# A change to a kernel

A Trainium2 kernel in raw Bass. Each change is traced through the code before it is run; then its result is given, and at the end why.

## The inputs

From the reference program:

~~~python
kernel_name = 'mk_flamingo_gated_d1_seqx_r4_3ad7b4'
~~~

The reference program's inputs, by name, type and shape:

~~~text
x: float32 [32, 100, 256]
ctx_1024: float32 [32, 361, 256]
mask_BxSxS2_bf1: bool [32, 100, 361]
g_xattn: float32 [1]
g_ffn: float32 [1]
L0_xattn_Wq: float32 [256, 256]
L0_xattn_bq: float32 [256]
L0_xattn_Wk: float32 [256, 256]
L0_xattn_bk: float32 [256]
L0_xattn_Wv: float32 [256, 256]
L0_xattn_bv: float32 [256]
L0_xattn_Wo: float32 [256, 256]
L0_xattn_bo: float32 [256]
L0_ffn_q_w: float32 [1024, 256]
L0_ffn_k_w: float32 [1024, 256]
L0_ffn_v_w: float32 [64, 256, 128]
L0_ffn_o_w: float32 [64, 128, 256]
L0_ffn_sel_v_w: float32 [64, 256]
L0_ffn_sel_o_w: float32 [64, 256]
L0_ffn_route_scale: float32 [1]
~~~

## The kernel

This version passes the check below. Parts that the changes do not touch are left out, as marked.

~~~python
from contextlib import ExitStack
import concourse.bass as bass
from concourse import mybir
F32 = mybir.dt.float32
F16 = mybir.dt.float16
U8 = mybir.dt.uint8
ALU = mybir.AluOpType
ACT = mybir.ActivationFunctionType
AX = mybir.AxisListType.X
NB, SQ, SK, D = 32, 100, 361, 256
T = NB * SQ
P = 128
NT = T // P
DC = D // P
# ... lines 15 to 22 left out
H, E, PD = 8, 8, 128
HE = H * E
WS = 64.0
EPS = 1e-5
BIG = 3.4028234663852886e38
# ... lines 28 to 36 left out
        self.n, self.par, self.half = n, par, half
# ... lines 38 to 41 left out
def fixed(n):
    return Batch(n, n % 2, n // 2)
# ... lines 44 to 55 left out
def later(b, n):
    if isinstance(b.n, int) and b.n + n >= NB:
        return None
    for _ in range(n):
        b = b.next()
    return b
class Store:
    def __init__(self, nc, ctx):
        self.nc, self.ctx = nc, ctx
    def sbuf(self, name, shape, dt=F32):
        return self.ctx.enter_context(self.nc.sbuf_tensor(name, shape, dt))
    def psum(self, name, shape):
        return self.ctx.enter_context(self.nc.psum_tensor(name, shape, F32))
    def sem(self, name):
        return self.ctx.enter_context(self.nc.semaphore(name))
    def sems(self, name, n):
        return [self.sem(f"{name}_{i}") for i in range(n)]
# ... lines 73 to 79 stand in the diff
    dve.wait_ge(s_step, base + 3)
    dve.tensor_tensor(half[:, :], half[:, :], var, ALU.mult).then_inc(s_step, 1)
    dve.wait_ge(s_step, base + 4)
    dve.tensor_scalar(half[:, :], half[:, :], -0.5, 1.5, ALU.mult, ALU.add).then_inc(s_step, 1)
    dve.wait_ge(s_step, base + 5)
    dve.tensor_tensor(rstd[:, :], rstd[:, :], half[:, :], ALU.mult).then_inc(s_step, 1)
    dve.wait_ge(s_step, base + 6)
def stage_queries(nc, k, sems, cross, x, g_xattn, g_ffn, wq_t, bq, ctx_t, weights, biases, q_parts):
    with ExitStack() as ctx:
        m, held = Store(nc, ctx), Store(nc, sems)
# ... lines 90 to 95 left out
        mv = m.sbuf("q_mv", [P, NT, 2])
        std, rstd, half = (m.sbuf(n, [P, NT]) for n in ("q_std", "q_rstd", "q_half"))
# ... lines 98 to 101 left out
        s_x = held.sems("q_s_x", 5)
        s_w = held.sem("q_s_w")
        s_id = held.sem("q_s_id")
        s_cw, s_cx = held.sem("q_s_cw"), held.sems("q_s_cx", 2)
        s_zero, s_chi, s_clo = (held.sem(f"q_s_{n}") for n in ("zero", "chi", "clo"))
        s_g, s_tanh = held.sem("q_s_g"), held.sem("q_s_tanh")
        s_st, s_mv, s_step, s_std = (held.sem(f"q_s_{n}") for n in ("st", "mv", "step", "std"))
        s_xn, s_t, s_xnt, s_q, s_hi, s_lo = (
            held.sem(f"q_s_{n}") for n in ("xn", "t", "xnt", "q", "hi", "lo"))
        s_out = held.sems("q_s_out", 4)
        def sync(sp, between):
# ... lines 113 to 120 left out
            for i, w in enumerate(weights):
                sp.dma_start(cross.w[:, i, :, :], w.rearrange("(c p) e -> p c e", p=P)).then_inc(s_cw, 16)
            bk, bv, bo = biases
            sp.dma_start(cross.bkc[:, :], bk).then_inc(s_cw, 16)
            sp.dma_start(cross.bvc[:, :], bv).then_inc(s_cw, 16)
            sp.dma_start(cross.bor[:, :], bo.rearrange("(a n) -> a n", a=1)).then_inc(s_cw, 16)
# ... lines 127 to 129 left out
            for g in range(4):
                between(g)
                cut = slice(g * T // 4, (g + 1) * T // 4)
                sp.wait_ge(s_hi, DC * NC // 4 * (g + 1))
                sp.dma_start(q_parts[0, :, cut].rearrange("(c p) t -> p c t", p=P),
                             qhi[:, :, cut]).then_inc(s_out[g], 16)
                sp.wait_ge(s_lo, DC * NC // 4 * (g + 1))
                sp.dma_start(q_parts[1, :, cut].rearrange("(c p) t -> p c t", p=P),
                             qlo[:, :, cut]).then_inc(s_out[g], 16)
        def gpsimd(pool):
            pool.memset(k.ident[:, :], 0.0).then_inc(s_id, 1)
            pool.wait_ge(s_id, 1)
            pool.affine_select(out=k.ident[:, :], in_=k.ident[:, :], compare_op=ALU.not_equal,
                               fill=1.0, base=0, pattern=[[-1, P]],
                               channel_multiplier=1).then_inc(s_id, 1)
            pool.memset(cross.qst[:, :, :, :], 0.0).then_inc(s_zero, 1)
            pool.memset(cross.vz[:, :, :, :, :, :], 0.0).then_inc(s_zero, 1)
            pool.memset(cross.ex[:, :, :], 0.0).then_inc(s_zero, 1)
            pool.wait_ge(s_cw, 96)
            pool.tensor_scalar(cross.bkc[:, :], cross.bkc[:, :], WS, None, ALU.mult).then_inc(s_zero, 1)
            for i in range(2):
                pool.tensor_scalar(cross.whi[:, i, :, :], cross.w[:, i, :, :], WS, None,
                                   ALU.mult).then_inc(s_chi, 1)
                pool.wait_ge(s_chi, 2 * i + 1)
                pool.tensor_scalar(cross.w[:, i, :, :], cross.w[:, i, :, :], WS, None,
                                   ALU.mult).then_inc(s_chi, 1)
                pool.wait_ge(s_chi, 2 * i + 2)
                pool.tensor_tensor(cross.wlo[:, i, :, :], cross.w[:, i, :, :], cross.whi[:, i, :, :],
                                   ALU.subtract).then_inc(s_clo, 1)
            for b in range(2):
                pool.wait_ge(s_cx[b], 16)
                pool.tensor_copy(cross.ctxh[:, b, :, :], cross.ctxb[:, b, :, :]).then_inc(s_chi, 1)
                pool.wait_ge(s_chi, 5 + b)
                pool.tensor_tensor(cross.ctxl[:, b, :, :], cross.ctxb[:, b, :, :],
                                   cross.ctxh[:, b, :, :], ALU.subtract).then_inc(s_clo, 1)
        def vector(dve, between):
            for t in range(NT):
                if t % 5 == 0:
                    dve.wait_ge(s_x[t // 5], 16)
                dve.bn_stats(st[:, t, :], xt[:, t, :]).then_inc(s_st, 1)
            dve.wait_ge(s_st, NT)
            for t in range(NT):
                dve.bn_aggr(mv[:, t, :], st[:, t, :]).then_inc(s_mv, 1)
            dve.wait_ge(s_mv, NT)
            rstd_steps(dve, mv, std, rstd, half, s_step, s_std, 0)
            def normalize(t, par):
                at_least(dve, s_t, t - 1)
                dve.tensor_scalar(xn[:, par, :], xt[:, t, :], mv[:, t, 0:1], rstd[:, t:t + 1],
                                  ALU.subtract, ALU.mult).then_inc(s_xn, 1)
            for t in range(NT):
                normalize(t, t % 2)
            dve.wait_ge(s_w, 32)
            for n in range(DC * NC):
                c, w = n % DC, n // DC
                dve.wait_ge(s_hi, n + 1)
                dve.scalar_tensor_tensor(
                    out=qlo[:, c, w * NW:(w + 1) * NW], in0=pq[:, n % 4, 0:NW],
                    scalar=bqc[:, c:c + 1], in1=qhi[:, c, w * NW:(w + 1) * NW],
                    op0=ALU.add, op1=ALU.subtract).then_inc(s_lo, 1)
                between(n)
        def scalar(act, between):
            act.wait_ge(s_g, 32)
            act.activation(k.tanh_g[:, :], k.tanh_g[:, :], ACT.Tanh).then_inc(s_tanh, 1)
            act.wait_ge(s_step, 1)
            act.activation(std[:, :], mv[:, :, 1], ACT.Sqrt).then_inc(s_std, 1)
            for t in range(NT):
                act.wait_ge(s_t, t + 1)
                act.activation(xnt[:, :, t * P:(t + 1) * P],
                               pt[:, t % 2, 0:DC * P].rearrange("p (c n) -> p c n", c=DC),
                               ACT.Copy).then_inc(s_xnt, 1)
            act.wait_ge(s_w, 32)
            for n in range(DC * NC):
                c, w = n % DC, n // DC
                act.wait_ge(s_q, n + 1)
                act.activation(qhi[:, c, w * NW:(w + 1) * NW], pq[:, n % 4, 0:NW],
                               ACT.Identity, bias=bqc[:, c:c + 1]).then_inc(s_hi, 1)
                between(n)
        def tensor(pe, between):
            pe.wait_ge(s_id, 2)
            for t in range(NT):
                pe.wait_ge(s_xn, t + 1)
                at_least(pe, s_xnt, t - 1)
                for c in range(DC):
                    last = pe.transpose(pt[:, t % 2, c * P:(c + 1) * P],
                                        xn[:, t % 2, c * P:(c + 1) * P], k.ident[:, :])
                last.then_inc(s_t, 1)
            pe.wait_ge(s_w, 32)
            pe.wait_ge(s_xnt, NT)
            for n in range(DC * NC):
                c, w = n % DC, n // DC
                at_least(pe, s_lo, n - 3)
                for kc in range(DC):
                    last = pe.matmul(pq[:, n % 4, 0:NW], wq[:, kc, c * P:(c + 1) * P],
                                     xnt[:, kc, w * NW:(w + 1) * NW],
                                     start=kc == 0, stop=kc == DC - 1)
                last.then_inc(s_q, 1)
                between(n)
        programs = Programs()
        programs.sync, programs.gpsimd = sync, gpsimd
        programs.vector, programs.scalar, programs.tensor = vector, scalar, tensor
        programs.s_weights, programs.s_split, programs.s_tanh = s_cw, s_clo, s_tanh
        programs.s_zero, programs.s_normalized, programs.s_stored = s_zero, s_xn, s_out
        return programs
def stage_cross(nc, k, sems, queries, cross, x, ctx_t, mask, q_parts, k_parts, big, mv, x1):
# ... lines 234 to 242 left out
    with ExitStack() as ctx:
# ... lines 244 to 271 left out
        s_ctx, s_kwh, s_kwl, s_kst, s_qst, s_mask, s_x, s_st = (
            held.sems(f"c_s_{n}", 2) for n in ("ctx", "kwh", "kwl", "kst", "qst", "mask", "x", "st"))
# ... lines 274 to 278 left out
        s_bn, s_mv, s_kept = (held.sem(f"c_s_{n}") for n in ("bn", "mv", "kept"))
        s_ch, s_cl = held.sem("c_s_ch"), held.sem("c_s_cl")
        s_rd, s_rdx, s_r, s_rt, s_an, s_o, s_x1 = (
# ... lines 282 to 292 left out
        def sync_programs(sp):
# ... lines 294 to 312 left out
            def stack_keys(b):
                for part, done, src, landed in ((0, s_khi, khi, s_kwh), (1, s_klo, klo, s_kwl)):
                    sp.wait_ge(done, DC * (b.n + 1))
# ... lines 316 to 318 left out
                for part, landed in enumerate((s_kwh, s_kwl)):
                    sp.wait_ge(landed[b.par], 16 * (b.half + 1))
# ... lines 321 to 326 left out
            def store(b):
                sp.wait_ge(s_x1, b.n + 1)
                sp.dma_start(x1[bass.ds(b.n * SQ, SQ), :], x1b[:, b.n, :]).then_inc(s_st[b.par], 16)
            def start(g):
                if g == 0:
                    for par in range(2):
                        sp.sem_inc(s_ctx[par], 16)
                    sp.wait_ge(queries.s_normalized, NT)
# ... lines 335 to 337 left out
                elif g == 1:
                    sp.wait_ge(queries.s_zero, 1)
                    sp.wait_ge(queries.s_stored[0], 32)
                    load_queries(fixed(0))
                elif g == 2:
                    stack_keys(fixed(1))
# ... lines 344 to 352 left out
                if not is_first(b):
                    store(b.before())
            def rest():
                for g in range(4):
# ... lines 357 to 365 stand in the diff
                at_least(pool, s_v, KC * (b.n - 1))
                pass_wait(pool, s_pass_pool)
                pool.tensor_copy(ctxh[:, b.par, :, :], ctxb[:, b.par, :, :]).then_inc(s_ch, 1)
                pool.wait_ge(s_ch, b.n + 1)
                pool.tensor_tensor(ctxl[:, b.par, :, :], ctxb[:, b.par, :, :], ctxh[:, b.par, :, :],
                                   ALU.subtract).then_inc(s_cl, 1)
            pool.wait_ge(queries.s_split, 4)
            pool.sem_inc(s_ch, 2)
            pool.sem_inc(s_cl, 2)
            def widen_mask(b):
                pool.wait_ge(s_mask[b.par], 16 * (b.half + 1))
                at_least(pool, s_sm, XH * (b.n - 1))
                pass_wait(pool, s_pass_pool)
                pool.tensor_scalar(mbias[:, b.par, :], mraw[:, b.par, :], BIG, -BIG,
                                   ALU.mult, ALU.add).then_inc(s_mb, 1)
            def bias_x(b):
                pool.wait_ge(s_x[b.par], 16 * (b.half + 1))
# ... lines 383 to 395 left out
        def vector_programs(dve):
            def bias_values():
                dve.memset(ones[:, :], 1.0).then_inc(s_one, 1)
                dve.wait_ge(s_one, 1)
                dve.wait_ge(queries.s_weights, 96)
                for c in range(DC):
                    dve.tensor_scalar(bvb[:, c, :], ones[:, :], bvc[:, c:c + 1], None,
                                      ALU.mult).then_inc(s_bvb, 1)
            def key_lo(b, c):
                dve.wait_ge(s_khi, DC * b.n + c + 1)
                at_least(dve, s_kwl[b.par], 16 * b.half)
                dve.scalar_tensor_tensor(out=klo[:, b.par, c, :], in0=p_p[:, c, 0:SK],
                                         scalar=bkc[:, c:c + 1], in1=khi[:, b.par, c, :],
                                         op0=ALU.add, op1=ALU.subtract).then_inc(s_klo, 1)
            def masked(b, h):
# ... lines 411 to 415 left out
                dve.tensor_tensor_reduce(
                    out=sm[:, h % 4, :], in0=p_s[0:SQ, h % 2, 0:SK], in1=mbias[:, b.par, :],
                    scale=-0.25 / WS, scalar=BIG, op0=ALU.add, op1=ALU.min,
# ... lines 419 to 432 left out
            def normalize(b):
                dve.wait_ge(s_pv, XH * (b.n + 1))
                dve.wait_ge(s_rt, b.n + 1)
                at_least(dve, s_o, b.n)
                dve.tensor_tensor(an[:, :], p_a[:, b.par, 0:DC * SQ], rt[:, :], ALU.mult).then_inc(s_an, 1)
            def residual(b):
                dve.wait_ge(s_o, b.n + 1)
                dve.wait_ge(s_xb, b.n + 1)
                dve.scalar_tensor_tensor(out=x1b[:, b.n, :], in0=p_a[0:SQ, b.par, 0:D],
                                         scalar=k.tanh_g[0:SQ, 0:1], in1=xbias[:, b.par, :],
                                         op0=ALU.mult, op1=ALU.add).then_inc(s_x1, 1)
            def moments(b):
                dve.wait_ge(s_x1, b.n + 1)
                at_least(dve, s_mv, b.n)
                pass_wait(dve, s_pass_dve)
                dve.bn_stats(st[:, :], x1b[:, b.n, :]).then_inc(s_bn, 1)
            def mean_var(b):
                dve.wait_ge(s_bn, b.n + 1)
                at_least(dve, s_kept, b.n)
                pass_wait(dve, s_pass_dve)
                dve.bn_aggr(smv[:, :], st[:, :]).then_inc(s_mv, 1)
            def keep(b):
                dve.wait_ge(s_mv, b.n + 1)
                dve.tensor_copy(mv[0:SQ, b.n, :], smv[:, :]).then_inc(s_kept, 1)
            def start(n):
# ... lines 458 to 462 left out
                elif n == 6:
                    dve.wait_ge(s_bo, 1)
                    dve.wait_ge(queries.s_tanh, 1)
                    dve.tensor_scalar(tgbo[:, :], p_p[:, 0, 0:D], k.tanh_g[:, 0:1], None,
                                      ALU.mult).then_inc(s_tg, 1)
            def body(b):
                for i in range(XH):
# ... lines 470 to 477 left out
                    if i == 7 and not is_first(b):
                        normalize(b.before())
                    if i == 11 and not is_first(b):
                        residual(b.before())
                    if i == 12 and not is_first(b):
                        moments(b.before())
                    if i == 13 and not is_first(b):
                        mean_var(b.before())
                    if i == 14 and not is_first(b):
                        keep(b.before())
            def rest():
                batches(dve, body)
                last = fixed(NB - 1)
# ... lines 491 to 502 stand in the diff
                at_least(act, s_kwh[b.par], 16 * b.half)
                act.activation(khi[:, b.par, c, :], p_p[:, c, 0:SK], ACT.Identity,
                               bias=bkc[:, c:c + 1]).then_inc(s_khi, 1)
            def values(b, c):
# ... lines 507 to 510 left out
                act.activation(vz[0:rows, b.par, c, :, 0:3:2, :],
                               p_p[0:rows, c % 2, 0:D].rearrange("p (j a d) -> p j a d", a=2, d=XD),
                               ACT.Copy, scale=1.0 / WS).then_inc(s_vz, 1)
# ... lines 514 to 521 left out
            def copy_rt(b):
                act.wait_ge(s_r, b.n + 1)
                at_least(act, s_an, b.n)
                act.activation(rt[:, :], p_a[:, b.par, RT:RT + DC * SQ], ACT.Copy).then_inc(s_rt, 1)
            def start(n):
# ... lines 527 to 529 left out
                elif n == 1:
                    act.wait_ge(queries.s_zero, 2)
# ... lines 532 to 556 left out
            def rest():
                act.wait_ge(queries.s_zero, 3)
                batches(act, body)
                last = fixed(NB - 1)
                for i in range(XH, XH + LAG_E):
                    lagging(last, i, LAG_E, copy_ext)
                copy_rt(last)
            return start, rest
        def tensor_programs(pe):
# ... lines 566 to 589 left out
            def scores(b, h):
                if h == 0:
                    pe.wait_ge(s_kst[b.par], 128 * (b.half + 1))
                    pe.wait_ge(s_qst[b.par], 128 * (b.half + 1))
# ... lines 594 to 633 left out
            def project(b, c):
                if c == 0:
                    pe.wait_ge(s_an, b.n + 1)
                last = pe.matmul(p_a[0:SQ, b.par, 0:D], an[:, c * SQ:(c + 1) * SQ], wo[:, c, :],
                                 start=c == 0, stop=c == DC - 1)
                if c == DC - 1:
                    last.then_inc(s_o, 1)
            def project_all(b):
                for c in range(DC):
                    project(b, c)
            def start(n):
# ... lines 645 to 653 left out
                elif n == 5:
                    pe.wait_ge(s_bvb, DC)
                    pe.wait_ge(s_klo, 2 * DC)
                    pe.wait_ge(queries.s_weights, 96)
# ... lines 658 to 676 left out
            def rest():
                pe.wait_ge(s_tg, 1)
                batches(pe, body)
                last = fixed(NB - 1)
                for i in range(XH, XH + LAG_A):
# ... lines 682 to 723 stand in the diff
        prob = big[:, 0:T].rearrange("p (g e) -> p g e", e=E)
        pick2 = big[:, T:2 * T].rearrange("p (g e) -> p g e", e=E)
# ... lines 726 to 734 stand in the diff
        VW = 2 * E * PD
        vw = m.sbuf("e_vw", [P, H // 2 * 2 * DC * VW], F16)
        vhalf = vw[:, :].rearrange("p (i w c n) -> p i w c n", i=H // 2, w=2, n=VW)
        xhi, xlo = (m.sbuf(f"e_x{n}", [P, DC, T], F16) for n in ("hi", "lo"))
        out = m.sbuf("e_out", [P, 2 * T])
        qko = out[:, :].rearrange("p (u t) -> p u t", u=2)
        vout = out[:, :].rearrange("p (t a d) -> p t a d", a=2, d=PD)
        xn = out[0:SQ, 0:4 * D].rearrange("p (b d) -> p b d", d=D)
        acc = m.sbuf("e_acc", [P, 2, 2, PD])
        dsum = m.sbuf("e_dsum", [P, 2, PD])
# ... lines 745 to 750 stand in the diff
        s_vst = held.sems("e_s_vst", 5)
        s_sel, s_rs, s_wq, s_wk = (held.sem(f"e_s_{n}") for n in ("sel", "rs", "wq", "wk"))
        s_vw, s_qo = held.sems("e_s_vw", 2), held.sems("e_s_qo", 2)
        s_ord, s_step, s_std, s_xnp = (held.sem(f"e_s_{n}") for n in ("ord", "step", "std", "xnp"))
        s_whi, s_wlo, s_xn, s_t, s_xhi, s_xlo, s_l, s_p, s_g = (
            held.sem(f"e_s_{n}") for n in ("whi", "wlo", "xn", "tr", "xhi", "xlo", "l", "p", "g"))
        s_qk, s_qe, s_vhi, s_vlo, s_vp = (held.sem(f"e_s_{n}") for n in ("qk", "qe", "vhi", "vlo", "vp"))
# ... lines 758 to 760 left out
        def normalize(eng, b):
            return eng.tensor_scalar(xn[:, b % 4, :], x1t[:, b, :], mv[0:SQ, b, 0:1], rstd[:, b:b + 1],
                                     ALU.subtract, ALU.mult)
        def logit_tiles(t, lag=0):
            old = lambda t: (t - 1) * SQ // P if 1 <= t < NB else NT if t >= NB else 0
            return range(old(t - lag - 1), old(t - lag))
        def turned(t):
            return (p_t[:, t % 4, 0:DC * SQ].rearrange("p (c n) -> p c n", c=DC),
                    slice(t * SQ, (t + 1) * SQ))
# ... lines 770 to 779 stand in the diff
            with sp.Fori(0, H) as i:
                for u in range(2):
                    sp.wait_ge(s_qe, QF + NC * (2 * i + u + 1))
                    sp.dma_start(qk_out[2 * i + u, :, :], qko[:, u, :]).then_inc(s_qo[u], 16)
            for u in range(2):
                sp.wait_ge(s_qo[u], 16 * (H + 1))
            sp.wait_ge(s_vlo, H)
        def sync_values(sp):
            def store(i, g):
                sp.wait_ge(s_vo, 50 * i + 10 * (g + 1) + 2)
                sp.dma_start(
                    v_out[640 * g:640 * g + 640, bass.ds(i * 2 * PD, 2 * PD)].rearrange(
                        "(t p) n -> p t n", p=P),
                    vout[:, 5 * g:5 * g + 5, :, :].rearrange("p t a d -> p t (a d)")
                ).then_inc(s_vst[g], 16)
            with sp.Fori(0, H // 2 - 1) as i:
                for g in range(5):
                    store(i, g)
            for g in range(5):
                sp.wait_ge(s_vst[g], 16 * 2)
            return lambda g: store(H // 2 - 1, g)
        def gpsimd(pool):
            for g in range(5):
                pool.sem_inc(s_vst[g], 16)
            pool.sem_inc(s_ts, 2)
            pool.sem_inc(s_vo, 2)
# ... lines 806 to 812 stand in the diff
                if h < 2:
                    pool.wait_ge(s_wlo, 2 + h)
                else:
                    pool.wait_ge(s_vlo, h - 1)
                pool.dma_start(wst[:, h % 2, :, :],
                             v_t[:, h * E * PD:(h + 1) * E * PD].rearrange("(c p) n -> p c n", p=P)
# ... lines 819 to 840 left out
                        unit(i, g, t, 1)
            def last_pair(t):
                if t % 5 == 0:
                    pool.wait_ge(s_vst[t // 5], 16 * (H // 2))
# ... lines 845 to 853 stand in the diff
                dve.tensor_tensor(xlo[:, :, tok], bank, xhi[:, :, tok], ALU.subtract).then_inc(s_xlo, 1)
            for t in range(NB):
                if t % 4 < 3:
                    at_least(dve, s_t, t - 3)
                    normalize(dve, t).then_inc(s_xn, 1)
# ... lines 859 to 868 stand in the diff
                dve.wait_ge(s_whi, 2 + w)
                dve.scalar_tensor_tensor(
                    out=qklo[:, :, w * H * PD:(w + 1) * H * PD], in0=wst[:, w, :, :], scalar=WS,
                    in1=qkhi[:, :, w * H * PD:(w + 1) * H * PD],
                    op0=ALU.mult, op1=ALU.subtract).then_inc(s_wlo, 1)
# ... lines 874 to 906 left out
            for h in range(H):
                cut = slice(h % 2 * E * PD, (h % 2 + 1) * E * PD)
                vhi, vlo = (vhalf[:, h // 2, w, :, cut] for w in range(2))
                dve.wait_ge(s_vw[h % 2], 16 * (h // 2 + 1))
                dve.tensor_scalar(vhi, wst[:, h % 2, :, :], WS, None, ALU.mult).then_inc(s_vhi, 1)
                dve.wait_ge(s_vhi, h + 1)
                dve.scalar_tensor_tensor(out=vlo, in0=wst[:, h % 2, :, :], scalar=WS,
                                         in1=vhi, op0=ALU.mult, op1=ALU.subtract).then_inc(s_vlo, 1)
            go = k.gates[:, :].rearrange("p (t a n) -> p t a n", a=2, n=HE)[:, :, 1, :]
            dve.tensor_scalar(go, go, k.tanh_g[:, 1:2], None, ALU.mult).then_inc(s_go, 1)
            def unit(i, t, hh):
                n = 50 * i + 2 * t + hh
                for e in range(4):
                    gate = k.gates[:, bass.ds(t * P + 2 * E * i + E * hh + e, 1)]
                    chain = s_even if e % 2 == 0 else s_odd
                    if e < 2:
# ... lines 923 to 925 left out
                        dve.tensor_scalar(acc[:, hh, e, :], p_v[:, hh, 0, e * PD:(e + 1) * PD], gate,
                                          None, ALU.mult).then_inc(chain, 1)
                    else:
                        dve.wait_ge(chain, 2 * n + 1)
                        last = dve.scalar_tensor_tensor(
                            out=acc[:, hh, e % 2, :], in0=p_v[:, hh, 0, e * PD:(e + 1) * PD],
                            scalar=gate, in1=acc[:, hh, e % 2, :], op0=ALU.mult, op1=ALU.add)
# ... lines 933 to 940 left out
                    unit(i, t, 0)
                    unit(i, t, 1)
            def last_pair(t):
                unit(H // 2 - 1, t, 0)
# ... lines 945 to 954 stand in the diff
                               scale=1.0 / WS).then_inc(s_p, 1)
            for t in range(NB):
# ... lines 957 to 964 stand in the diff
                    cut = slice(part * H * PD // PARTS, (part + 1) * H * PD // PARTS)
                    last = act.activation(qkhi[:, :, w * H * PD:(w + 1) * H * PD][:, :, cut],
                                          wst[:, w, :, cut], ACT.Copy, scale=WS)
                    if part == PARTS - 1:
                        last.then_inc(s_whi, 1)
            for n in (*logit_tiles(NB - 1), *logit_tiles(NB)):
                probabilities(n)
            act.sem_inc(s_qe, QF)
            with act.Fori(0, H) as i:
                for u in range(2):
                    act.wait_ge(s_qo[u], 16 * i + 16)
                    for c in range(NC):
                        act.wait_ge(s_qk, NC * (2 * i + u) + c + 1)
                        act.activation(qko[:, u, c * NW:(c + 1) * NW], p_q[:, c % QF, 0:NW],
                                       ACT.Copy).then_inc(s_qe, 1)
            act.sem_inc(s_av, 8)
            def unit(i, t, hh):
# ... lines 982 to 984 left out
                for e in range(4):
                    gate = k.gates[:, bass.ds(t * P + 2 * E * i + E * hh + 4 + e, 1)]
                    act.activation(tmp[:, hh, e, :], p_v[:, hh, 1, e * PD:(e + 1) * PD], ACT.Copy,
                                   scale=gate).then_inc(s_av, 1)
            with act.Fori(0, H // 2 - 1) as i:
                with act.Fori(0, NT) as t:
                    unit(i, t, 0)
                    unit(i, t, 1)
            def last_pair(t):
# ... lines 994 to 1003 stand in the diff
                for n, (c, a, b) in enumerate((c, a, b) for c in range(DC)
                                              for a, b in ((xhi, shi), (xhi, slo), (xlo, shi))):
                    last = pe.matmul(p_q[:, t % QF, 0:P], a[:, c, tok], b[:, c, :],
                                     start=n == 0, stop=n == 3 * DC - 1)
                last.then_inc(s_l, 1)
            for t in range(NB):
# ... lines 1010 to 1012 left out
                    pe.wait_ge(s_xnp, t // 4 + 1)
                at_least(pe, s_xlo, t - 3)
                for c in range(DC):
# ... lines 1016 to 1021 stand in the diff
                logits(n)
            pe.wait_ge(s_p, NT)
            for part in range(2):
                pe.wait_ge(s_wlo, 2 + part)
                with pe.Fori(part * H, (part + 1) * H) as u:
                    for w in range(NC):
                        pe.wait_ge(s_qe, NC * u + w + 1)
                        tok = slice(w * NW, (w + 1) * NW)
# ... lines 1030 to 1036 left out
            def unit(i, t, hh):
                n = 50 * i + 2 * t + hh
                for half in range(2):
# ... lines 1040 to 1043 left out
                    col = 2 * DC * VW * i + E * PD * hh + half * 512
                    for j, (c, a, w) in enumerate((c, a, w) for c in range(DC)
                                                  for a, w in ((xhi, 0), (xhi, 1), (xlo, 0))):
                        last = pe.matmul(p_v[:, hh, half, :], a[:, c, bass.ds(t * P, P)],
                                         vw[:, bass.ds(col + (w * DC + c) * VW, 512)],
# ... lines 1049 to 1052 left out
                    unit(i, t, 0)
                    unit(i, t, 1)
            def last_pair(t):
                unit(H // 2 - 1, t, 0)
# ... lines 1057 to 1063 stand in the diff
        return programs
def stage_attention_out(nc, k, sems, experts, x1, qk, v, o_w, y):
    SCALE = PD ** -0.5 / WS ** 2
    GB = 4
    GC = GB * SQ
    NGR = NB // GB
# ... lines 1070 to 1076 left out
    PIECE = E * D // PIECES
    class Tile:
        def __init__(self, h, j, place, last=False):
# ... lines 1080 to 1094 left out
    def heads(eng, group, tile, piece, rest, end=lambda x: None):
# ... lines 1096 to 1124 left out
    with ExitStack() as ctx:
        m, held = Store(nc, ctx), Store(nc, sems)
# ... lines 1127 to 1139 left out
        s_q, s_k, s_v = (held.sems(f"a_s_{n}", 2) for n in ("q", "k", "v"))
        s_s, s_mx, s_mxs, s_ex, s_rs, s_n, s_t, s_ext, s_c, s_hi, s_lo = (
            held.sem(f"a_s_{n}") for n in ("s", "mx", "mxs", "ex", "rs", "n", "t", "ext", "c", "hi", "lo"))
        s_x, s_y, s_w, s_whi, s_wlo = (held.sem(f"o_s_{n}") for n in ("x", "y", "w", "whi", "wlo"))
# ... lines 1144 to 1150 left out
        def load_qk(sp, b):
# ... lines 1152 to 1154 left out
            sp.dma_start(qb[:, b.par, :], qk[h, :, tok]).then_inc(s_q[b.par], 16)
            sp.dma_start(kb[:, b.par, :], qk[h + H, :, tok]).then_inc(s_k[b.par], 16)
# ... lines 1157 to 1159 left out
        def sync_first(sp):
            load_qk(sp, fixed(0))
            load_qk(sp, fixed(1))
            for jj in range(PIECES):
                load_piece(sp, 0, jj)
# ... lines 1165 to 1217 left out
        def gpsimd(pool, last_pair):
            def normalize(b):
                pool.wait_ge(s_rs, b.n + 1)
                rows = ex[:, b.par, :].rearrange("p (i s) -> p i s", i=GB)
                pool.tensor_tensor(rows, rows, rsum[:, b.par, :].unsqueeze(2).broadcast_to([SQ, GB, SQ]),
                                   ALU.mult).then_inc(s_n, 1)
            def tile(h, buf, x):
                pool.wait_ge(s_side, DVE_AHEAD + x.dve + len(DVE_PAIRS[x.place]))
                for r in range(len(ACT_PAIRS[x.place])):
                    for j in range(2):
                        n = 2 * (x.act + r) + j
                        pool.wait_ge(s_av, 2 * ACT_AHEAD + n + 1)
                        pool.wait_ge(s_pool, POOL_AHEAD + n)
                        pass_wait(pool, s_pass_pool)
                        pool.tensor_tensor(side[:, x.t, :], side[:, x.t, :],
                                           tmp[:, slot(x, r), j, :], ALU.add).then_inc(s_pool, 1)
            def group(b, tiles):
                for i, one in enumerate(tiles):
                    one()
                    if i == 0:
                        normalize(b)
                if not tiles:
                    normalize(b)
            CLEARED = TT * (NGR - 1)
            def beside(t):
                last_pair(t)
                if t % TT == 1 and t < CLEARED:
                    pool.memset(side[:, t - 1:t - 1 + TT, :], 0.0).then_inc(s_clear, 1)
            first_head(pool, group, beside)
            pool.memset(side[:, CLEARED:NT, :], 0.0).then_inc(s_pool, POOL_AHEAD)
            heads(pool, group, tile, lambda h, buf, jj: None, lambda: None)
        def vector(dve, last_pair):
# ... lines 1250 to 1294 left out
            def piece(h, buf, jj):
                dve.wait_ge(s_whi, PIECES * h + jj + 1)
                cut = bass.ds(jj * PIECE, PIECE)
# ... lines 1298 to 1304 left out
            def rest():
                b = fixed(NB * H // GB - 1)
                copy_ext(b)
                low(b, place(b))
# ... lines 1309 to 1314 left out
        def scalar(act, last_pair):
            act.sem_inc(s_av, 2 * ACT_AHEAD)
            def exps(b):
# ... lines 1318 to 1320 left out
                for i in range(GB):
                    cut = slice(i * SQ, (i + 1) * SQ)
# ... lines 1323 to 1326 left out
            def high(b, col):
                act.wait_ge(s_c, b.n + 1)
                act.activation(chi[:, col], p_c[:, 0:GC], ACT.Copy).then_inc(s_hi, 1)
            def tile(h, buf, x):
                for r, q in enumerate(ACT_PAIRS[x.place]):
# ... lines 1332 to 1335 left out
                    for j in range(2):
                        gate = k.gates[:, bass.ds(x.t * P + HE + h * E + 2 * q + j, 1)]
                        act.activation(tmp[:, slot(x, r), j, :], p_y[:, q, j, :], ACT.Copy,
                                       scale=gate).then_inc(s_av, 1)
# ... lines 1340 to 1347 left out
            def piece(h, buf, jj):
                act.wait_ge(s_w, 16 * (PIECES if isinstance(h, int) and h == 0 else PIECES * h + jj + 1))
                cut = bass.ds(jj * PIECE, PIECE)
                act.activation(whi[:, buf, cut], wst[:, cut], ACT.Copy, scale=WS).then_inc(s_whi, 1)
            first_head(act, group, last_pair, piece)
            act.wait_ge(s_g, 1)
            def rest():
                b = fixed(NB * H // GB - 1)
                high(b, place(b))
            heads(act, group, tile, piece, rest)
        def tensor(pe, last_pair):
            def scores(b):
                pe.wait_ge(s_q[b.par], 16 * (b.half + 1))
                pe.wait_ge(s_k[b.par], 16 * (b.half + 1))
                at_least(pe, s_ex, b.n - 1)
                for i in range(GB):
                    cut = slice(i * SQ, (i + 1) * SQ)
# ... lines 1365 to 1367 left out
            def turn(b):
                pe.wait_ge(s_n, b.n + 1)
                at_least(pe, s_ext, b.n)
                for i in range(GB):
                    cut = slice(i * SQ, (i + 1) * SQ)
                    last = pe.transpose(p_t[0:SQ, cut], ex[:, b.par, cut], k.ident[0:SQ, 0:SQ])
                last.then_inc(s_t, 1)
            def attend(b):
                pe.wait_ge(s_v[b.par], 16 * (b.half + 1))
                pe.wait_ge(s_ext, b.n + 1)
                at_least(pe, s_lo, b.n)
                for i in range(GB):
                    cut = slice(i * SQ, (i + 1) * SQ)
                    last = pe.matmul(p_c[:, cut], vb[:, b.par, i, :], ext[:, cut], start=True, stop=True)
                last.then_inc(s_c, 1)
            def tile(h, buf, x):
                if x.place == 0:
                    pe.wait_ge(s_wlo, PIECES * (h + 1))
# ... lines 1386 to 1389 left out
                for q in range(4):
# ... lines 1391 to 1396 left out
                    cut = slice(2 * D * q, 2 * D * (q + 1))
# ... lines 1398 to 1412 left out
            def rest():
                b = fixed(NB * H // GB - 1)
                turn(b)
                attend(b)
            first_head(pe, group, last_pair)
            pe.wait_ge(experts.s_gated_dve, 2 + NT * H)
            pe.wait_ge(experts.s_gated_act, 8 + 4 * NT * H)
            heads(pe, group, tile, lambda h, buf, jj: None, rest)
        programs = Programs()
# ... lines 1422 to 1446 stand in the diff
    k = Constants()
    m = Store(nc, ctx)
    k.ident = m.sbuf("ident", [P, P])
    k.tanh_g = m.sbuf("tanh_g", [P, 2])
    k.gates = m.sbuf("gates", [P, NT * 2 * HE])
    return k
def cross_inputs(nc, ctx):
# ... lines 1454 to 1458 left out
    c.whi, c.wlo = (m.sbuf(f"c_w{n}", [P, 2, DC, D], F16) for n in ("hi", "lo"))
    c.ctxb = m.sbuf("c_ctx", [P, 2, DC, SK])
    c.ctxh, c.ctxl = (m.sbuf(f"c_ctx{n}", [P, 2, DC, SK], F16) for n in ("hi", "lo"))
# ... lines 1462 to 1465 left out
def flamingo(nc, x, ctx_t, mask, g_xattn, g_ffn, wq, bq, wk, bk, wv, bv, wo, bo, sel, qw, kw, vw, ow, rs, y):
    def scratch(name, shape, dt=F32):
        return nc.dram_tensor(name, shape, dt, kind="Internal").ap()
    q_parts = scratch("q_parts", [2, D, T], F16)
    k_parts = scratch("k_parts", [2, 2, D, SK], F16)
    x1 = scratch("x1", [T, D])
    qk = scratch("qk", [2 * H, PD, T])
    v = scratch("v", [T, H * PD])
    with ExitStack() as ctx, ExitStack() as sems:
        k = constants(nc, ctx)
        with ExitStack() as inner:
# ... lines 1477 to 1490 stand in the diff
    from concourse.bass_utils import run_bass_kernel_spmd
    def arr(name):
        return np.asarray(inputs[name])
    def turned(name):
# ... lines 1495 to 1497 left out
    sel = np.concatenate([arr("L0_ffn_sel_v_w"), arr("L0_ffn_sel_o_w")], axis=0)
# ... lines 1499 to 1523 left out
~~~

## The check

Each version is built for the chip and then run in the instruction-level simulator with its race detector on. The run must end, and the outputs must be finite and agree with the reference within bounds. A version can fail by a data race, a semaphore race, a deadlock, NaN or inf, wrong values, a read of memory that it has not written, or a refusal by the build. The simulator fills memory that was never written with NaN and refuses most reads of bytes that still belong to an earlier tile.

## Change 1, to the kernel above

~~~diff
--- before.py
+++ after.py
@@ -73,7 +73,7 @@
 def rstd_steps(dve, mv, std, rstd, half, s_step, s_std, base):
     var = mv[:, :, 1]
     dve.tensor_scalar(var, var, EPS, None, ALU.add).then_inc(s_step, 1)
-    dve.wait_ge(s_std, 1)
+    dve.wait_ge(s_std, base // 6 + 1)
     dve.reciprocal(rstd[:, :], std[:, :]).then_inc(s_step, 1)
     dve.wait_ge(s_step, base + 2)
     dve.tensor_tensor(half[:, :], rstd[:, :], rstd[:, :], ALU.mult).then_inc(s_step, 1)
@@ -357,9 +357,10 @@
                     sp.wait_ge(queries.s_stored[g], 32)
                 batches(sp, body)
                 store(fixed(NB - 1))
-                for par in range(2):
-                    sp.wait_ge(s_st[par], 16 * NB // 2)
             return start, rest
+        def sync_stored(sp):
+            for par in range(2):
+                sp.wait_ge(s_st[par], 16 * NB // 2)
         def gpsimd(pool):
             def split(b):
                 pool.wait_ge(s_ctx[b.par], 16 * (b.half + 1))
@@ -491,12 +492,17 @@
                 for i in range(XH, XH + LAG_C):
                     lagging(last, i, LAG_C, copy_ext)
                 rden_spread(last)
-                normalize(last)
-                residual(last)
-                moments(last)
-                mean_var(last)
-                keep(last)
-            return start, rest
+            def tail(n):
+                last = fixed(NB - 1)
+                if n == 0:
+                    normalize(last)
+                else:
+                    residual(last)
+                    moments(last)
+                    mean_var(last)
+                    keep(last)
+                    dve.wait_ge(s_kept, NB)
+            return start, rest, tail
         def scalar_programs(act):
             def key_hi(b, c):
                 act.wait_ge(s_k, DC * b.n + c + 1)
@@ -682,42 +688,17 @@
                     lagging(last, i, LAG_T, turn)
                     lagging(last, i, LAG_A, attend)
                 turn_rden(last)
-                for c in range(DC):
-                    project(last, c)
-            return start, rest
+            def tail():
+                project_all(fixed(NB - 1))
+            return start, rest, tail
         programs = Programs()
         programs.sync, programs.gpsimd = sync_programs, gpsimd
         programs.vector, programs.scalar, programs.tensor = vector_programs, scalar_programs, tensor_programs
+        programs.sync_stored, programs.s_x1 = sync_stored, s_x1
         return programs
 class Programs:
     pass
-def stage_attention_in(nc, queries, cross):
-    with nc.Block() as block:
-        @block.sync
-        def _(sp):
-            start, rest = cross.sync(sp)
-            queries.sync(sp, start)
-            rest()
-        @block.gpsimd
-        def _(pool):
-            queries.gpsimd(pool)
-            cross.gpsimd(pool)
-        @block.vector
-        def _(dve):
-            start, rest = cross.vector(dve)
-            queries.vector(dve, start)
-            rest()
-        @block.scalar
-        def _(act):
-            start, rest = cross.scalar(act)
-            queries.scalar(act, start)
-            rest()
-        @block.tensor
-        def _(pe):
-            start, rest = cross.tensor(pe)
-            queries.tensor(pe, start)
-            rest()
-def stage_experts_in(nc, k, sems, big, mv, sel_t, q_t, k_t, v_t, rs, qk_out, v_out):
+def stage_experts_in(nc, k, sems, cross, big, mv, sel_t, q_t, k_t, v_t, rs, qk_out, v_out):
     with ExitStack() as ctx:
         m, held = Store(nc, ctx), Store(nc, sems)
         x1t = big[0:SQ, :].rearrange("p (b d) -> p b d", d=D)
@@ -726,9 +707,6 @@
         pick1 = k.gates[:, :].rearrange("p (g e) -> p g e", e=E)
         wst = m.sbuf("e_wst", [P, 2, DC, H * PD])
         qkhi, qklo = (m.sbuf(f"e_qk{n}", [P, DC, 2 * H * PD], F16) for n in ("hi", "lo"))
-        sst = m.sbuf("e_sst", [P, DC, P])
-        shi, slo = (m.sbuf(f"e_s{n}", [P, DC, P], F16) for n in ("hi", "lo"))
-        std, rstd, half = (m.sbuf(n, [SQ, NB]) for n in ("e_std", "e_rstd", "e_half"))
         m1, m2, top, tot = (m.sbuf(f"e_{n}", [P, NT * 2 * H]) for n in ("m1", "m2", "top", "tot"))
         order = m.sbuf("e_order", [P, E])
         rsb = m.sbuf("e_rs", [P, 1])
@@ -745,6 +723,10 @@
         rest = big[:, 2 * T:2 * T + 12 * PD].rearrange("p (a e d) -> p a e d", a=2, d=PD)
         tmp, tsum = rest[:, :, 0:4, :], rest[:, :, 4:6, :]
         tsum1 = m.sbuf("e_tsum1", [P, 2, PD])
+        sst = m.sbuf("e_sst", [P, DC, P])
+        shi, slo = (m.sbuf(f"e_s{n}", [P, DC, P], F16) for n in ("hi", "lo"))
+        std, rstd, half = (m.sbuf(n, [SQ, NB]) for n in ("e_std", "e_rstd", "e_half"))
+        FIRST, REST = slice(0, NB - 2), slice(NB - 2, NB)
         p_t = m.psum("e_pt", [P, 4, 512])
         p_v = m.psum("e_pv", [P, 2, 2, 512])
         p_q = p_v[:, :, :, :].rearrange("p a b n -> p (a b) n")
@@ -770,10 +752,20 @@
         NG = NT * 2 * H
         QF = 4
         PARTS = NB // 8
+        def sync_first(sp):
+            sp.dma_start(sst[:, :, :], sel_t.rearrange("(c p) e -> p c e", p=P)).then_inc(s_sel, 16)
+        def vector_first(dve):
+            dve.wait_ge(s_whi, 1)
+            dve.scalar_tensor_tensor(out=slo[:, :, :], in0=sst[:, :, :], scalar=WS,
+                                     in1=shi[:, :, :], op0=ALU.mult,
+                                     op1=ALU.subtract).then_inc(s_wlo, 1)
+        def scalar_first(act):
+            act.wait_ge(s_sel, 16)
+            act.activation(shi[:, :, :], sst[:, :, :], ACT.Copy, scale=WS).then_inc(s_whi, 1)
         def sync(sp):
             for u in range(2):
                 sp.sem_inc(s_qo[u], 16)
-            sp.dma_start(sst[:, :, :], sel_t.rearrange("(c p) e -> p c e", p=P)).then_inc(s_sel, 16)
+            sp.wait_ge(cross.s_x1, NB)
             sp.dma_start(rsb[:, :], rs.partition_broadcast(P)).then_inc(s_rs, 16)
             sp.dma_start(wst[:, 0, :, :], q_t.rearrange("(c p) n -> p c n", p=P)).then_inc(s_wq, 16)
             sp.dma_start(wst[:, 1, :, :], k_t.rearrange("(c p) n -> p c n", p=P)).then_inc(s_wk, 16)
@@ -806,7 +798,10 @@
             pool.wait_ge(s_step, 6)
             for b in range(3, NB, 4):
                 at_least(pool, s_t, b - 3)
+                if b >= NB - 2:
+                    pool.wait_ge(s_step, 12)
                 normalize(pool, b).then_inc(s_xnp, 1)
+            pool.wait_ge(cross.s_x1, NB)
             for e in range(E):
                 pool.memset(order[:, e:e + 1], float(E - e)).then_inc(s_ord, 1)
             for h in range(H):
@@ -845,9 +840,11 @@
                 unit(H // 2 - 1, t // 5, t, 0)
                 unit(H // 2 - 1, t // 5, t, 1)
             return last_pair
-        def vector(dve):
+        def vector(dve, tail):
             dve.sem_inc(s_ds, 2)
-            rstd_steps(dve, mv[0:SQ, :, :], std, rstd, half, s_step, s_std, 0)
+            def root(cut, base):
+                rstd_steps(dve, mv[0:SQ, cut, :], std[:, cut], rstd[:, cut], half[:, cut], s_step, s_std, base)
+            root(FIRST, 0)
             def x_lo(t):
                 bank, tok = turned(t)
                 dve.wait_ge(s_xhi, t + 1)
@@ -859,10 +856,11 @@
                 if t >= 2:
                     x_lo(t - 2)
                 if t == 1:
-                    dve.wait_ge(s_whi, 1)
-                    dve.scalar_tensor_tensor(out=slo[:, :, :], in0=sst[:, :, :], scalar=WS,
-                                             in1=shi[:, :, :], op0=ALU.mult,
-                                             op1=ALU.subtract).then_inc(s_wlo, 1)
+                    tail(0)
+                if t == 3:
+                    tail(1)
+                if t == 4:
+                    root(REST, 6)
             x_lo(NB - 2)
             x_lo(NB - 1)
             for w in range(2):
@@ -945,10 +943,11 @@
                 unit(H // 2 - 1, t, 1)
             return last_pair
         def scalar(act):
-            act.wait_ge(s_step, 1)
-            act.activation(std[:, :], mv[0:SQ, :, 1], ACT.Sqrt).then_inc(s_std, 1)
-            act.wait_ge(s_sel, 16)
-            act.activation(shi[:, :, :], sst[:, :, :], ACT.Copy, scale=WS).then_inc(s_whi, 1)
+            def root(cut, base):
+                act.wait_ge(s_step, base + 1)
+                act.activation(std[:, cut], mv[0:SQ, cut, 1], ACT.Sqrt).then_inc(s_std, 1)
+            root(FIRST, 0)
+            done = 0
             def probabilities(t):
                 act.wait_ge(s_l, t + 1)
                 act.activation(big[:, t * P:(t + 1) * P], p_q[:, t % QF, 0:P], ACT.Sigmoid,
@@ -957,8 +956,12 @@
                 bank, tok = turned(t)
                 act.wait_ge(s_t, t + 1)
                 act.activation(xhi[:, :, tok], bank, ACT.Copy).then_inc(s_xhi, 1)
-                for n in logit_tiles(t, lag=1):
-                    probabilities(n)
+                if t == 4:
+                    root(REST, 6)
+                if t >= 4:
+                    for n in range(done, logit_tiles(t, lag=1).stop):
+                        probabilities(n)
+                    done = logit_tiles(t, lag=1).stop
                 if t >= NB // 2 and t % 2 == 0:
                     w, part = divmod((t - NB // 2) // 2, PARTS)
                     act.wait_ge((s_wq, s_wk)[w], 16)
@@ -994,10 +997,12 @@
                 unit(H // 2 - 1, t, 0)
                 unit(H // 2 - 1, t, 1)
             return last_pair
-        def tensor(pe):
+        def tensor(pe, tail):
             def logits(t):
                 if t == 0:
                     pe.wait_ge(s_wlo, 1)
+                if t == 1:
+                    pe.wait_ge(cross.s_x1, NB)
                 pe.wait_ge(s_xlo, -(-(t + 1) * P // SQ))
                 at_least(pe, s_p, t - QF + 1)
                 tok = slice(t * P, (t + 1) * P)
@@ -1016,6 +1021,8 @@
                     last = pe.transpose(p_t[:, t % 4, c * SQ:(c + 1) * SQ],
                                         xn[:, t % 4, c * P:(c + 1) * P], k.ident[0:SQ, 0:SQ])
                 last.then_inc(s_t, 1)
+                if t == 1:
+                    tail()
                 for n in logit_tiles(t):
                     logits(n)
             for n in logit_tiles(NB):
@@ -1057,7 +1064,8 @@
                 unit(H // 2 - 1, t, 1)
             return last_pair
         programs = Programs()
-        programs.sync, programs.sync_values, programs.gpsimd = sync, sync_values, gpsimd
+        programs.sync_first, programs.sync, programs.sync_values = sync_first, sync, sync_values
+        programs.gpsimd, programs.vector_first, programs.scalar_first = gpsimd, vector_first, scalar_first
         programs.vector, programs.scalar, programs.tensor = vector, scalar, tensor
         programs.s_gates, programs.s_values_stored = s_go, s_vst
         programs.s_gated_dve, programs.s_gated_act = s_ds, s_av
@@ -1422,25 +1430,44 @@
         programs.sync_first, programs.sync, programs.gpsimd = sync_first, sync, gpsimd
         programs.vector, programs.scalar, programs.tensor = vector, scalar, tensor
         return programs
-def stage_experts(nc, e, o):
+def layer(nc, queries, cross, e, o):
     with nc.Block() as block:
         @block.sync
         def _(sp):
+            start, rest = cross.sync(sp)
+            queries.sync(sp, start)
+            e.sync_first(sp)
+            rest()
             e.sync(sp)
             o.sync_first(sp)
-            o.sync(sp, e.sync_values(sp))
+            store_values = e.sync_values(sp)
+            cross.sync_stored(sp)
+            o.sync(sp, store_values)
         @block.gpsimd
         def _(pool):
+            queries.gpsimd(pool)
+            cross.gpsimd(pool)
             o.gpsimd(pool, e.gpsimd(pool))
         @block.vector
         def _(dve):
-            o.vector(dve, e.vector(dve))
+            start, rest, tail = cross.vector(dve)
+            queries.vector(dve, start)
+            e.vector_first(dve)
+            rest()
+            o.vector(dve, e.vector(dve, tail))
         @block.scalar
         def _(act):
+            start, rest = cross.scalar(act)
+            queries.scalar(act, start)
+            e.scalar_first(act)
+            rest()
             o.scalar(act, e.scalar(act))
         @block.tensor
         def _(pe):
-            o.tensor(pe, e.tensor(pe))
+            start, rest, tail = cross.tensor(pe)
+            queries.tensor(pe, start)
+            rest()
+            o.tensor(pe, e.tensor(pe, tail))
 class Constants:
     pass
 def constants(nc, ctx):
@@ -1477,14 +1504,13 @@
             m = Store(nc, inner)
             big = m.sbuf("big", [P, NB * D])
             mv = m.sbuf("x1_mv", [P, NB, 2])
-            with ExitStack() as innermost, ExitStack() as sems:
+            with ExitStack() as innermost:
                 c = cross_inputs(nc, innermost)
                 queries = stage_queries(nc, k, sems, c, x, g_xattn, g_ffn, wq, bq, ctx_t, (wk, wv, wo), (bk, bv, bo), q_parts)
                 cross = stage_cross(nc, k, sems, queries, c, x, ctx_t, mask, q_parts, k_parts, big, mv, x1)
-                stage_attention_in(nc, queries, cross)
-            e = stage_experts_in(nc, k, sems, big, mv, sel, qw, kw, vw, rs, qk, v)
+            e = stage_experts_in(nc, k, sems, cross, big, mv, sel, qw, kw, vw, rs, qk, v)
         o = stage_attention_out(nc, k, sems, e, x1, qk, v, ow, y)
-        stage_experts(nc, e, o)
+        layer(nc, queries, cross, e, o)
 def kernel(**inputs):
     import concourse.bacc as bacc
     import numpy as np
~~~

### Trace

1. The diff in order.
 - `rstd_steps`: the `s_std` target becomes `base // 6 + 1`.
 - Cross sync: the final `s_st` waits move out of `rest` into `sync_stored`.
 - Cross vector: the last batch's normalize, residual, moments, mean_var and keep move into `tail(0)` and `tail(1)`, with a wait on `s_kept`.
 - Cross tensor: the last projection moves into `tail()`.
 - `stage_attention_in` disappears, and with it the block end between the stages.
 - Experts: `sst`, `shi`, `slo`, `std`, `rstd`, `half` are allocated later. The sel load and split become `*_first`. The rstd work is cut into `FIRST` (0..29) and `REST` (30, 31).
 - Sync, pool and `logits(1)` gain waits on `cross.s_x1`. Act guards `probabilities` with `t >= 4`.
 - `layer` joins all programs in one block. The outer `sems` holds all semaphores.

2. Do the `rstd` counts close? FIRST has base 0: the variance add gives `s_step` 1, Act does Sqrt and gives `s_std` 1, DVE ends at `s_step` 6. REST has base 6: the add gives 7, Act waits `base + 1` = 7, `s_std` becomes 2, DVE waits `6 // 6 + 1` = 2, and the last wait is 12. Pool takes b=3..27 after 6 and b=31 only after `wait_ge(s_step, 12)`. DVE normalizes 30 long after REST. Every count is reachable and monotone.

3. Is `mv` complete for each slice? In `rest`, body(31) runs `mean_var(30)`, which waits `s_kept` 30, so keep(0..29) have landed. That is exactly `FIRST = slice(0, NB - 2)`. The write of keep(30) touches column 30 only, outside FIRST. `tail(1)` ends in `dve.wait_ge(s_kept, NB)`, so 30 and 31 are visible before `root(REST, 6)`. The Trainium skill's Vector engine page warns that a same-engine read after write needs a semaphore; both slices have one.

4. Can the new order deadlock? DVE: FIRST, normalize(0), normalize(1), `tail(0)`. PE: turns 0 and 1, then `tail()` waits `s_an` 32, which `tail(0)` gives. The latter needs `s_pv`, `s_rt` and `s_o` 31, all from the two `rest` programs. At DVE t=2: normalize(2), x_lo(0) after Act's `s_xhi` 1. At t=3: x_lo(1), then `tail(1)` waits `s_o` 32, given by PE after t=1. PE t=3 needs pool's `s_xnp` 1, which needs only `s_step` 6.
 PE t=4: normalize(4) is issued by DVE after tail(1). `logits(1)` then waits `s_x1` 32, given in tail(1), and `s_xlo` 3, given by x_lo(2) at DVE t=4, which needs Act's t=2. Act t=4 waits `s_t` 5, then `s_step` 7, which DVE gives after x_lo(2). No cycle appears.

5. Are the probability indices unchanged? `old(3)` = 200 // 128 = 1 and `old(4)` = 2. Act t=4 runs range(0, 1); t=5 runs range(1, 2). At t=16, `old(15)` = 1400 // 128 = 10. At t=31, `old(30)` = 2900 // 128 = 22. The later loops cover `old(30)`..NT, so `probabilities` 22..24 follow. All 25 tiles appear once.

6. The early split: Act waits `s_sel` 16 and issues `s_whi` 1, then DVE gives `s_wlo` 1. The load is issued by `sync_first` after the query stores. The later targets `2 + w` still count from this first increment.

7. PSUM across the removed boundary: `p_t` takes four banks and `p_q` four more. Before the last residual, PE writes `p_t` banks for t = 0..3 and `p_q` bank 0 through `logits(0)`. `logits(1)` waits for `s_x1`. The last batch's `p_a` plane, par 1, must lie among the last three banks. The allocation lines of the cross stage are left out, so this is not decided here; the wait at exactly `t == 1` fits such a layout.

8. SBUF across the boundary: `wst`, `rsb` and `order` wait for `s_x1` 32. `xn`, `xhi` and `xlo` are written earlier, while `an`, `rt`, `xbias` and `wo` live on for the tail. moments(31) and mean_var(31) even use `st` and `smv` after `s_x1` is 32. Their addresses are left out as well. `sst` and its neighbours, written during cross, now lie at the high end; the moved allocations leave the sum unchanged.

9. Which waits went away with the removed block? The waits on `s_st`, and the block end. What did they protect? `store(b)` is `sp.dma_start(x1[...], x1b[:, b.n, :]).then_inc(s_st[b.par], 16)`. It writes DRAM `x1` and it reads `x1b`. The DRAM side is covered: `cross.sync_stored(sp)` waits 16 * 32 // 2 = 256 on both parities before `o.sync`.

10. What of the SBUF side? `big` is passed to the cross stage, and experts read the same rows as `x1t = big[0:SQ, :].rearrange("p (b d) -> p b d", d=D)` without any load; so `x1b[:, b.n, :]` is batch b of `big`. Batch 0 occupies columns 0..255, partitions 0..99.
 `probabilities(0)` writes `big[:, 0:P]`, partitions 0..127, columns 0..127. `probabilities(24)` ends at column 3199, inside batch 12. So these writes land on the sources of stores 0..12.

11. Does another chain order store(0) before `probabilities(0)`? Act's waits in the experts' `scalar` up to there: `s_std`'s partner `s_step` 1, `s_t` 1..5, `s_step` 7, `s_l` 1. Behind them lie `s_xn`, `s_xnp`, `s_x1`, `s_kept`, `s_o`. All are compute increments; `s_x1` means the residual was written, which permits the store to start and says nothing of its end. `s_sel` comes from a DMA issued before `rest()`. Loads issued by SP after store(0) are waited for, but the Trainium skill's DMA page states that completion is not FIFO per issuing engine, and the trace takes it here that only the transfer's own full semaphore count proves it done.
 In the printed code only `sync_stored` waits on `s_st`, and SP reaches it after `e.sync_values`. That is after all of Act's 25 probability tiles.

12. Could a hidden line close it? `store` is printed whole and does not wait on `s_st`. Lines 344 to 352 of the SP body are left out and are not guessed at. In wall time store(0) would be finished long before, so values would stay right; the fault is one of missing order. The later uses, `pick2` at columns 3200..6399 and `rest` (`tmp` and `tsum`) from 6400, cover batches 12..30 and stand under the same question.

13. Weighing: counts, slices and progress close. The cross layout in SBUF and PSUM stays open but looks deliberately arranged. The finding is the write-after-read on `big`: the store DMAs read it, Act's Sigmoid output overwrites it, and the wait that separated them now comes later on another engine. A happens-before detector would be expected to report this first, at `probabilities(0)`. The remaining doubt is an unseen wait or a looser treatment of DMAs on one queue.

Verdict before the run: it fails with a data race (chance of passing: 40 in 100).

### Result

The version passed the check. It also gave the right result on a Trainium2 chip.

## Why change 1 passed

A near version failed with a data race:

~~~text
RaceCondition: Single-core race (core 0)
READ(x1_mv) without proper synchronization with prior op WRITE(x1_mv) which is DVE instruction #1745, but this READ is only synchronized with DVE instructions through #1744.
Prior Instruction I-4318 : DVE TensorCopy wait:S[c_s_mv]>=32 out=[dt.float32@x1_mv_set+62:[[64, 100], [1, 2]]] in=[dt.float32@c_smv_set:[[2, 100], [1, 2]]]  update:S[c_s_kept]++1
[cut]
~~~

From that version to this one:

~~~diff
--- before.py
+++ after.py
@@ -502,4 +502,5 @@
                     mean_var(last)
                     keep(last)
+                    dve.wait_ge(s_kept, NB)
             return start, rest, tail
         def scalar_programs(act):
~~~

The riskiest place is the hand-over of `mv`. `keep` writes it with `dve.tensor_copy(mv[0:SQ, b.n, :], smv[:, :])`. `root(REST, 6)` then reads and rewrites `mv[0:SQ, cut, :]` for batches 30 and 31, on the same engine and now inside the same block.

The deciding rule is in the skill's Vector page and the message: program order on DVE does not make a read after a write safe, so the writer's completion must be waited for. `dve.wait_ge(s_kept, NB)` does this; 32 is reached only when all 32 copies are done.

Without it, the near version's message names the batch 31 copy: offset 62 is 31 * 2, and `wait:S[c_s_mv]>=32` belongs to `keep(last)`. It found `x1_mv` read with DVE synchronized only through #1744, while that write is #1745. The reader is likely the first `tensor_scalar` of `root(REST, 6)`.

`FIRST` needs no such line: `mean_var(30)` already waits for `s_kept` 30, which covers columns 0 to 29. The old kernel had `stage_attention_in` in its own block, whose end stood between the copies and `rstd_steps`.

The trace in hindsight. Step 11 went wrong where it let "only the transfer's own full semaphore count proves it done" decide a case in which only the store's read matters. It took the absence of an `s_st` wait as a missing order and applied the page's rule on DMA completion. But `store` only reads `big`. The DMA page also says that when a later descriptor of the same engine and queue completes, an earlier one has finished reading. SP issues later loads that compute waits for. `s_wq` and `s_wk` cover 128 partitions, hence all 16 engines, and Act waits for both before `tmp` is used. `tmp` ends at column 7680, and `rest`, which also holds `tsum`, ends at column 7936, where batch 31 begins, so that batch's store is not touched by them. For `probabilities(0)` a later per-batch load likely does the same; its issue lines are not printed, and how the detector models this is not shown.

Step 12's "the fault is one of missing order" and step 13's ranking therefore do not stand. Step 3 had closed the real risk correctly, with the right line.

To carry over. When a block boundary is removed, find for each write and read on DVE that it separated a wait that proves the earlier one complete, or an explicit drain. For a store whose source is overwritten, ask separately whether its read is finished and whether its write has landed.
